# A change to a kernel

A Trainium2 kernel in raw Bass. Each change is traced through the code before it is run; then its result is given, and at the end why.

## The inputs

The reference program's inputs, by name, type and shape:

~~~text
x: float32 [4096, 512]
adj: float32 [4096, 4096]
L0_gnn_rel_pair_index: int32 [10000, 2]
L0_gnn_Wq: float32 [512, 512]
L0_gnn_bq: float32 [512]
L0_gnn_Wk: float32 [512, 512]
L0_gnn_bk: float32 [512]
L1_gnn_W: float32 [8, 512, 64]
L1_gnn_a1: float32 [8, 64]
L1_gnn_a2: float32 [8, 64]
L1_gnn_W1: float32 [256, 512]
L1_gnn_b1: float32 [256]
L1_gnn_W2: float32 [128, 256]
L1_gnn_b2: float32 [128]
L1_gnn_W3: float32 [256, 128]
L1_gnn_b3: float32 [256]
L1_gnn_W4: float32 [512, 256]
L1_gnn_b4: float32 [512]
~~~

## The kernel

This version passes the check below. Parts that the changes do not touch are left out, as marked.

~~~python
import concourse.bass as bass
from concourse import mybir
from contextlib import ExitStack
P = 128
N, F, H, DH = 4096, 512, 8, 64
NT, KF = N // P, F // P
RP, RC = 125, 80
RT = -(-RP * RC // P)
LIST = (RT + 1) * P
SEC, SECS = 512, N // 512
DS, NS = 256, N // 256
GT = 4
# ... lines 13 to 19 stand in the diff
CR = 16
DIAG, EPS = 1e-7, 1e-5
SHIFT = 34.0
BIG = 1.0e30
OFF = 16384.0
M1, M2, M3 = 256, 128, 256
f32, f16, i32, u8 = mybir.dt.float32, mybir.dt.float16, mybir.dt.int32, mybir.dt.uint8
ALU = mybir.AluOpType
ACT = mybir.ActivationFunctionType
AX = mybir.AxisListType.X
class Chain:
    def __init__(self, eng, sem, base=0):
        self.eng, self.sem, self.base, self.n = eng, sem, base, 0
    def then(self, ins):
        self.n += 1
        ins.then_inc(self.sem, 1)
        self.eng.wait_ge(self.sem, self.base + self.n)
def tiles_of(ap):
    return ap.rearrange("(t p) f -> p t f", p=P)
def stage(nc, ctx, of):
    sems = []
    def give_back():
        nc.clear_and_free_semaphores(sems)
        nc.all_engine_barrier()
    ctx.callback(give_back)
    def sb(name, shape, dt=f32):
        return ctx.enter_context(nc.sbuf_tensor(f"{of}_{name}", shape, dt))
    def ps(name, shape):
        return ctx.enter_context(nc.psum_tensor(f"{of}_{name}", shape, f32))
    def sem(name):
        sems.append(nc.alloc_semaphore(f"{of}_{name}"))
        return sems[-1]
    return sb, ps, sem
class Kept:
    pass
def make_kept(nc, ctx):
    k = Kept()
    def sb(name, shape, dt=f32):
        return ctx.enter_context(nc.sbuf_tensor(name, shape, dt))
# ... lines 59 to 61 left out
    k.before = sb("before", [P, P])
    k.ones = sb("ones", [P, P])
    k.w = sb("w", [P, KF, F])
    k.wa = sb("wa", [P, KF, 2 * H])
    k.scale = sb("scale", [P, 2])
    k.deg = sb("deg", [P, NT])
    k.nlist = sb("nlist", [P, 1], i32)
# ... lines 69 to 74 stand in the diff
    k.rel_d = dram("rel_d", [N, F])
    k.stats_d = dram("stats_d", [N, SR])
    k.coef_d = dram("coef_d", [N, CR])
    k.list_d = dram("list_d", [LIST, 1])
    k.tot_d = dram("tot_d", [1, P])
    k.x1_d = dram("x1_d", [N, F])
    k.trow_d = dram("trow_d", [H, N])
    k.empty_d = dram("empty_d", [N, 1])
    k.bcol_d = dram("bcol_d", [1, F])
    return k
def split_features(nc, k, ins, xs):
    with ExitStack() as ctx:
        sb, ps, sem = stage(nc, ctx, "split")
# ... lines 88 to 99 left out
        block = ctx.enter_context(nc.Block())
        @block.sync
        def _(sp):
            sp.dma_start(k.w[:, :, :], ins["W"].rearrange("(t p) f -> p t f", p=P)).then_inc(w_in, 16)
            sp.dma_start(a_row[:, 0, :], ins["a1"].broadcast_to([P, F])).then_inc(w_in, 16)
            sp.dma_start(a_row[:, 1, :], ins["a2"].broadcast_to([P, F])).then_inc(w_in, 16)
            for i in range(PIECES):
                sp.dma_start(x_sb[:, CH * i:CH * (i + 1), :],
                             tiles_of(ins["x"])[:, CH * i:CH * (i + 1), :]).then_inc(x_in[i], 16)
            sp.dma_start(k.ident[:, :], ins["ident"]).then_inc(const_in, 16)
            sp.dma_start(k.before[:, :], ins["before"]).then_inc(const_in, 16)
            sp.wait_ge(const_in, 32)
        @block.vector
        def _(dve):
# ... lines 114 to 130 left out
            nc.vector.tensor_reduce(own_max[:, :], part_max[:, :], AX, ALU.max).then_inc(own_ready, 1)
# ... lines 132 to 137 left out
            nc.vector.tensor_scalar(k.scale[:, 1:2].bitcast(i32), exponent[:, :],
                                    float(-(14 << 23)), None, ALU.add).then_inc(scale_ready, 1)
# ... lines 140 to 148 left out
        def _(gp):
            gp.wait_ge(own_ready, 1)
            nc.gpsimd.partition_all_reduce(all_max[:, :], own_max[:, :], P,
                                           bass.bass_isa.ReduceOp.max).then_inc(max_ready, 1)
        @block.scalar
        def _(act):
            act.wait_ge(scale_ready, 1)
            for i in range(PIECES):
                nc.scalar.activation(xs[:, CH * i:CH * (i + 1), 0:F], x_sb[:, CH * i:CH * (i + 1), :], ACT.Copy,
                                     scale=k.scale[:, 0:1]).then_inc(high_ready, 1)
def neighbour_sums(nc, k, ins, xs, key_row):
    with ExitStack() as ctx:
        sb, ps, sem = stage(nc, ctx, "sums")
        R = 4
# ... lines 163 to 168 left out
        blank = sb("blank", [P, LIST // P])
# ... lines 170 to 190 left out
        pool_step, gate, dve_step, keys_ready, sp_gate = sem("pool_step"), sem("gate"), sem("dve_step"), sem("keys_ready"), sem("sp_gate")
        flag_ld, tot_st, tot_ld, list_st, row_ld = (sem("flag_ld"), sem("tot_st"), sem("tot_ld"),
                                                    sem("list_st"), sem("row_ld"))
        block = ctx.enter_context(nc.Block())
        adj_t = tiles_of(ins["adj_t"])
        @block.sync
        def _(sp):
            sp.dma_start(pairs[:, :, :], ins["pairs"].rearrange("(p c) two -> p c two", p=RP)).then_inc(pairs_ld, 16)
            sp.sem_inc(agg_st, 16)
            def load(s, c):
                sp.wait_ge(cast_done, s * PIECES + c + 1)
                sp.sem_inc(sp_gate, 1)
                sp.dma_start(adj_in[:, c % R, :, :],
                             adj_t[:, CH * c:CH * (c + 1), bass.ds(s * SEC, SEC)]).then_inc(adj_ld[c % R], 16)
            def store_sums(s):
                sp.wait_ge(agg_ready, s + 2)
                sp.sem_inc(sp_gate, 1)
                sp.dma_start(tiles_of(k.agg_d)[:, bass.ds(s * 4, 4), :], agg[:, :, :]).then_inc(agg_st, 16)
# ... lines 209 to 216 left out
            sp.dma_start(k.list_d.rearrange("(p c) o -> p (c o)", p=P), blank[:, :]).then_inc(fills, 16)
# ... lines 218 to 227 left out
            sp.wait_ge(agg_st, 16 * (SECS + 1))
        @block.scalar
        def _(act):
            act.sem_inc(cast_done, R)
            with act.Fori(0, SECS) as s:
                for c in range(PIECES):
                    act.wait_ge(adj_ld[c % R], 16 * (2 * s + c // R + 1))
                    act.wait_ge(sums_done, s * PIECES + c + 1)
                    act.wait_ge(marked, s * PIECES + c + 1)
                    nc.scalar.activation(adj16[:, c % R, :, :], adj_in[:, c % R, :, :],
                                         ACT.Copy).then_inc(cast_done, 1)
# ... lines 239 to 285 left out
        def _(gp):
# ... lines 287 to 320 left out
            half = P // 2
# ... lines 322 to 373 left out
    got.earlier, got.count, got.index_f = sb("earlier", [P, P]), sb("count", [P, 1]), sb("index_f", [P, 1])
    return got
def relation_scores(nc, k, ins, key_row, att_all, weight_all):
    with ExitStack() as ctx:
        sb, ps, sem = stage(nc, ctx, "score")
# ... lines 379 to 407 left out
        dve_step, gate, blanks = sem("dve_step"), sem("gate"), sem("blanks")
        LINKS = 24
        block = ctx.enter_context(nc.Block())
        @block.sync
        def _(sp):
            sp.dma_start(wq[:, :, :], tiles_of(ins["wq_t"])).then_inc(w_ld, 16)
            sp.dma_start(wk[:, :, :], tiles_of(ins["wk_t"])).then_inc(w_ld, 16)
            sp.dma_start(bqk[:, 0, :], ins["bq"]).then_inc(w_ld, 16)
            sp.dma_start(bqk[:, 1, :], ins["bk"]).then_inc(w_ld, 16)
            sp.wait_ge(w_ld, 64)
            n = sp.value_load(k.nlist[0:1, 0:1], min_val=0, max_val=RP * RC)
            def tile(t):
                sp.wait_ge(tile_done, t + 1)
                sp.sem_inc(gate, 1)
                sp.dma_start(key_col[:, :], k.list_d[bass.ds(t * P, P), :]).then_inc(key_ld, 16)
            listed_tiles(sp, n, tile)
# ... lines 424 to 505 left out
        def _(act):
            act.wait_ge(blanks, 1)
            n = act.value_load(k.nlist[0:1, 0:1], min_val=0, max_val=RP * RC)
            def tile(t):
                act.wait_ge(turned, t + 1)
                nc.scalar.copy(xt_sub[:, :], ps_xs[:, :]).then_inc(turned_sb, 1)
                nc.scalar.copy(xt_obj[:, :], ps_xo[:, :]).then_inc(turned_sb, 1)
                act.wait_ge(qk_ready, t + 1)
                nc.scalar.copy(q_sb[:, :], ps_q[:, :]).then_inc(q_copied, 1)
                act.wait_ge(drop_ready, t + 1)
                nc.scalar.activation(ex[:, :, :], drop[:, :, :], ACT.Exp).then_inc(ex_ready, 1)
            listed_tiles(act, n, tile)
        @block.gpsimd
        def _(gp):
            gp.sem_inc(tile_done, 1)
            n = gp.value_load(k.nlist[0:1, 0:1], min_val=0, max_val=RP * RC)
            def tile(t):
# ... lines 523 to 531 left out
                gp.indirect_dma_start(k.stats_d, bass.IndirectOffsetOnAxis(ap=first_i[:, 0:1], axis=0), new[:, :],
                                      None, bounds_check=N - 1, oob_is_err=False).then_inc(new_st, 16)
# ... lines 534 to 536 left out
def node_coefficients(nc, k, ins, c_all, cx_all):
    with ExitStack() as ctx:
        sb, ps, sem = stage(nc, ctx, "coef")
# ... lines 540 to 545 left out
        rows = sb("rows", [P, NT, CR])
        diag_bias = sb("diag_bias", [P, 1])
        empty = sb("empty", [P, NT])
        st_ld, loop_ld, rows_st = sem("st_ld"), sem("loop_ld"), sem("rows_st")
        dve_step, ex_ready, bias_ready, rows_ready = sem("dve_step"), sem("ex_ready"), sem("bias_ready"), sem("rows_ready")
        block = ctx.enter_context(nc.Block())
        @block.sync
        def _(sp):
            sp.dma_start(stats[:, :, :], tiles_of(k.stats_d)).then_inc(st_ld, 16)
            sp.dma_start(loop[:, :], ins["adj_diag"]).then_inc(loop_ld, 16)
            sp.wait_ge(rows_ready, 1)
            sp.dma_start(tiles_of(k.coef_d), rows[:, :, :]).then_inc(rows_st, 16)
            sp.dma_start(k.empty_d.rearrange("(t p) o -> p (t o)", p=P), empty[:, :],
                         allow_slow_non_contiguous=True).then_inc(rows_st, 16)
            sp.wait_ge(rows_st, 32)
        @block.scalar
        def _(act):
            act.wait_ge(st_ld, 16)
            act.wait_ge(bias_ready, 1)
            nc.scalar.activation(ex0[:, :, :], stats[:, :, 0:H], ACT.Exp, scale=-1.0)
            nc.scalar.activation(exd[:, :, :], stats[:, :, 0:H], ACT.Exp, scale=-1.0,
                                 bias=diag_bias[:, 0:1]).then_inc(ex_ready, 1)
        @block.vector
        def _(dve):
# ... lines 570 to 583 left out
            nc.vector.tensor_copy(rows[:, :, 0:H], stats[:, :, 0:H]).then_inc(rows_ready, 1)
# ... lines 585 to 591 left out
def relation_values(nc, k, ins, att_all, weight_all):
    with ExitStack() as ctx:
        sb, ps, sem = stage(nc, ctx, "value")
# ... lines 595 to 601 left out
        rise, weight = sb("rise", [P, H]), sb("weight", [P, 1])
# ... lines 603 to 609 left out
        dve_step, gate = sem("dve_step"), sem("gate")
        LINKS = 16
        block = ctx.enter_context(nc.Block())
        @block.sync
        def _(sp):
            n = sp.value_load(k.nlist[0:1, 0:1], min_val=0, max_val=RP * RC)
            def tile(t):
                sp.wait_ge(tile_done, t + 1)
                sp.sem_inc(gate, 1)
                sp.dma_start(key_col[:, :], k.list_d[bass.ds(t * P, P), :]).then_inc(key_ld, 16)
            listed_tiles(sp, n, tile)
# ... lines 621 to 649 left out
        def _(pe):
            n = pe.value_load(k.nlist[0:1, 0:1], min_val=0, max_val=RP * RC)
            def tile(t):
                pe.wait_ge(diag_ready, t + 1)
                nc.tensor.matmul(ps_seg[:, 0:P], k.ones[:, :], diag[:, :], start=True,
                                 stop=True).then_inc(seg_ready, 1)
                pe.wait_ge(value_ready, t + 1)
                nc.tensor.matmul(ps_val[:, :], same[:, :], value[:, :], start=True,
                                 stop=True).then_inc(val_summed, 1)
            listed_tiles(pe, n, tile)
        @block.scalar
        def _(act):
            n = act.value_load(k.nlist[0:1, 0:1], min_val=0, max_val=RP * RC)
            def tile(t):
                act.wait_ge(drop_ready, t + 1)
                nc.scalar.activation(ex[:, :, :], drop[:, :, :], ACT.Exp).then_inc(ex_ready, 1)
            listed_tiles(act, n, tile)
        @block.gpsimd
        def _(gp):
            gp.sem_inc(tile_done, 1)
            n = gp.value_load(k.nlist[0:1, 0:1], min_val=0, max_val=RP * RC)
            def tile(t):
                gp.wait_ge(diag_ready, t + 1)
                gp.sem_inc(gate, 1)
                for rows, table, index in ((coef, k.coef_d, got.sub_i), (x_obj, ins["x"], got.obj_i),
                                           (rel_old, k.rel_d, got.sub_i)):
                    gp.indirect_dma_start(rows[:, :], None, table, bass.IndirectOffsetOnAxis(ap=index[:, 0:1], axis=0),
                                          bounds_check=N - 1, oob_is_err=False).then_inc(gath_ld, 16)
                gp.wait_ge(new_ready, t + 1)
                gp.sem_inc(gate, 1)
                gp.indirect_dma_start(k.rel_d, bass.IndirectOffsetOnAxis(ap=first_i[:, 0:1], axis=0), rel_new[:, :],
                                      None, bounds_check=N - 1, oob_is_err=False).then_inc(new_st, 16)
# ... lines 682 to 684 left out
def source_index(nc, k, ins, ls):
    with ExitStack() as ctx:
        sb, ps, sem = stage(nc, ctx, "index")
        upto = sb("upto", [P, P], f16)
        cum = sb("cum", [NT, NS, P])
        cnt, cnt16 = sb("cnt", [NT, NS]), sb("cnt16", [NT, NS], f16)
        excl = sb("excl", [NT, NS])
        one16 = sb("one16", [NT, P], f16)
# ... lines 693 to 698 stand in the diff
        ps_cum, ps_cnt = ps("ps_cum", [P, NS * P]), ps("ps_cnt", [P, 2, F])
        up_ready, cum_ps, cnt_ready, cnt_ps, sum_ready, diff_ps = (
            sem("up_ready"), sem("cum_ps"), sem("cnt_ready"), sem("cnt_ps"), sem("sum_ready"), sem("diff_ps"))
        iotas, dve_step, const_ld = sem("iotas"), sem("dve_step"), sem("const_ld")
        block = ctx.enter_context(nc.Block())
        @block.gpsimd
        def _(gp):
            nc.gpsimd.iota(slot_i[:, :], [[P, NT]], base=0, channel_multiplier=1)
            nc.gpsimd.iota(row_i[:, :], [[1, N]], base=0, channel_multiplier=0)
            nc.gpsimd.iota(sec_i[:, :], [[1, NS]], base=0, channel_multiplier=0).then_inc(iotas, 1)
        @block.sync
        def _(sp):
            sp.dma_start(ls.differ[:, :], ins["differ"]).then_inc(const_ld, 16)
            sp.dma_start(ls.tile_step[:, :], ins["tile_step"]).then_inc(const_ld, 16)
# ... lines 713 to 718 stand in the diff
                                        start=True, stop=True)
            last.then_inc(cum_ps, 1)
            pe.wait_ge(cnt_ready, 1)
# ... lines 722 to 728 left out
                                        start=True, stop=True)
            last.then_inc(diff_ps, 1)
        @block.vector
# ... lines 732 to 737 stand in the diff
            dve.wait_ge(iotas, 1)
            nc.vector.tensor_copy(ls.slot[:, :], slot_i[:, :])
            nc.vector.tensor_copy(ls.slot_row[:, :], row_i[:, :])
            nc.vector.tensor_copy(ls.sec_no[:, :], sec_i[:, :])
            dve.wait_ge(cum_ps, 1)
# ... lines 743 to 748 stand in the diff
            nc.vector.tensor_tensor(cum[:, :, :], sums, excl[:, :].unsqueeze(2).broadcast_to([NT, NS, P]),
                                    ALU.add).then_inc(sum_ready, 1)
            step.then(nc.vector.tensor_scalar(groups_i[:, :], ps_cnt[:, 1, 0:NS], float(GT * P - 1), None, ALU.add))
            step.then(nc.vector.tensor_single_scalar(groups_i[:, :], groups_i[:, :], (GT * P).bit_length() - 1,
                                                     ALU.arith_shift_right))
            step.then(nc.vector.tensor_scalar(groups_f[:, :], groups_i[:, :], float(MG), None, ALU.max))
# ... lines 755 to 771 left out
def section_groups(eng, k, s, group):
    both = eng.value_load(k.groups[0:1, bass.ds(s, 1)], min_val=MG, max_val=(NS - 1) * NT // GT * PACK + NT // GT)
    n = eng.snap(both % PACK, min_val=MG, max_val=NT // GT)
    first = eng.snap(both // PACK, min_val=0, max_val=(NS - 1) * NT // GT)
    for q in range(MG):
        group(q, first + q)
    with eng.If(n > MG):
        with eng.Fori(MG, NT // GT) as q:
            with eng.If(n > q):
                group(q, first + q)
def source_lists(nc, k, ls):
    with ExitStack() as ctx:
        sb, ps, sem = stage(nc, ctx, "list")
# ... lines 785 to 789 left out
        ones_ready, dve_step, gate = sem("ones_ready"), sem("dve_step"), sem("gate")
        found_kept = sem("found_kept")
        block = ctx.enter_context(nc.Block())
        @block.sync
        def _(sp):
            sp.wait_ge(k.rows_st, 16 * PIECES)
        @block.scalar
        def _(act):
            with act.Fori(0, NS) as s:
                def begin(q, g):
                    for b in range(GT):
                        act.wait_ge(chosen, GT * g + b + 1)
                        act.sem_inc(gate, 1)
                        nc.scalar.activation(begun[0:NT, b, :], ls.slot_row[:, bass.ds(q * GT * P + b * P, P)],
                                             ACT.Sign, bias=ls.lead[:, bass.ds(s, 1)]).then_inc(begun_ready, 1)
                section_groups(act, k, s, begin)
        @block.tensor
        def _(pe):
            pe.sem_inc(chosen, GT)
            pe.wait_ge(ones_ready, 1)
            with pe.Fori(0, NS) as s:
                def choose(q, g):
                    for b in range(GT):
                        pe.wait_ge(begun_ready, GT * g + b + 1)
                        pe.wait_ge(counted, GT * g + b + 1)
                        pe.sem_inc(gate, 1)
# ... lines 816 to 820 left out
        def _(dve):
            nc.vector.memset(begun[NT:TR, :, :], 1.0).then_inc(ones_ready, 1)
            dve.sem_inc(counted, GT)
            dve.sem_inc(found_kept, 1)
            with dve.Fori(0, NS) as s:
                def count(q, g):
                    dve.wait_ge(found_kept, g + 1)
                    for b in range(GT):
                        m = q * GT + b
                        dve.wait_ge(chosen, GT * g + b + 1 + GT)
# ... lines 831 to 834 left out
                    dve.wait_ge(dve_step, GT * (g + 1))
# ... lines 836 to 838 left out
def list_rows(nc, k, ls):
    with ExitStack() as ctx:
        sb, ps, sem = stage(nc, ctx, "rows")
        dve_step = sem("dve_step")
        block = ctx.enter_context(nc.Block())
        @block.vector
        def _(dve):
            step = Chain(dve, dve_step)
            step.then(nc.vector.tensor_tensor(ls.node[:, :, :], ls.node[:, :, :], ls.tile_node[:, :, :], ALU.add))
            nc.vector.tensor_copy(k.index[:, :, :, 0], ls.node[:, :, :])
            step.then(nc.vector.scalar_tensor_tensor(ls.node[:, :, :], ls.node[:, :, :], float(NS),
                                                     ls.sec_no[:, :].unsqueeze(2).broadcast_to([P, NS, NT]),
                                                     ALU.mult, ALU.add))
            nc.vector.tensor_scalar(k.index[:, :, :, 1], ls.node[:, :, :], float(N * NS - 1), None, ALU.min)
# ... lines 853 to 866 left out
def project_nodes(nc, k, ins, c_all, cx_all, row_all, sd_all, s_row, x_sum):
    with ExitStack() as ctx:
        sb, ps, sem = stage(nc, ctx, "node")
# ... lines 870 to 883 left out
        turned, turned_sb, projected, copied = sem("turned"), sem("turned_sb"), sem("projected"), sem("copied")
        dve_step, gate, pool_step = sem("dve_step"), sem("gate"), sem("pool_step")
        moments_ready, rstd_ready = sem("moments_ready"), sem("rstd_ready")
        LINKS = 3
        block = ctx.enter_context(nc.Block())
        @block.sync
        def _(sp):
            sp.sem_inc(x1_st[0], 16)
            sp.sem_inc(x1_st[1], 16)
            def load(t, b):
                sp.wait_ge(parts_used, t + 1)
                sp.sem_inc(gate, 1)
                for i, table in enumerate((k.agg_d, ins["x"], k.rel_d)):
                    sp.dma_start(parts[:, b, i, :], table[bass.ds(t * P, P), :]).then_inc(part_ld[b], 16)
            def store(t, b):
                sp.wait_ge(x1_ready, t + 1)
                sp.sem_inc(gate, 1)
                sp.dma_start(k.x1_d[bass.ds(t * P, P), :], x1[:, b, :]).then_inc(x1_st[b], 16)
# ... lines 902 to 912 left out
        def _(dve):
            dve.sem_inc(parts_used, 2)
            with dve.Fori(0, NT // 2) as pair:
                for b in range(2):
                    t = 2 * pair + b
                    step = Chain(dve, dve_step, t * LINKS)
                    dve.wait_ge(part_ld[b], 48 * (pair + 1))
# ... lines 920 to 929 left out
                    dve.wait_ge(x1_st[b], 16 * (pair + 1))
# ... lines 931 to 936 left out
        def _(gp):
            gp.sem_inc(x1_summed, 2)
            nc.gpsimd.memset(minus_half[:, :], -0.5)
            nc.gpsimd.memset(x_sum[:, :], 0.0).then_inc(pool_step, 1)
            gp.wait_ge(pool_step, 1)
            with gp.Fori(0, NT // 2) as pair:
                for b in range(2):
                    t = 2 * pair + b
                    gp.wait_ge(moments_ready, t + 1)
                    gp.sem_inc(gate, 1)
                    nc.gpsimd.tensor_scalar(rstd[:, b:b + 1], moments[:, b, 1:2], EPS, None,
                                            ALU.add).then_inc(pool_step, 1)
                    gp.wait_ge(pool_step, t + 2)
# ... lines 950 to 955 left out
        def _(pe):
# ... lines 957 to 963 left out
            def project(t, b):
                pe.wait_ge(turned_sb, t + 1)
                pe.wait_ge(copied, t + 1)
# ... lines 967 to 974 left out
            with pe.Fori(0, NT // 2 - 1) as pair:
                turn(2 * pair + 1, 1)
                project(2 * pair, 0)
                turn(2 * pair + 2, 0)
                project(2 * pair + 1, 1)
# ... lines 980 to 983 left out
        def _(act):
            act.sem_inc(copied, 2)
            def keep_turned(t, b):
                act.wait_ge(turned, t + 3)
# ... lines 988 to 994 stand in the diff
            keep_turned(0, 0)
            with act.Fori(0, NT // 2 - 1) as pair:
                keep_turned(2 * pair + 1, 1)
                keep_projected(2 * pair, 0)
                keep_turned(2 * pair + 2, 0)
                keep_projected(2 * pair + 1, 1)
# ... lines 1001 to 1003 left out
def attention_factors(nc, k, row_all, sd_all, s_row, x_sum, wh_sum):
    with ExitStack() as ctx:
        sb, ps, sem = stage(nc, ctx, "fact")
        d_own, d_max, d_col = sb("d_own", [P, H]), sb("d_max", [P, H]), sb("d_col", [H, 1])
        d_off = sb("d_off", [P, NT, H])
# ... lines 1009 to 1022 left out
        block = ctx.enter_context(nc.Block())
        @block.vector
        def _(dve):
# ... lines 1026 to 1028 left out
            nc.vector.tensor_reduce(d_own[:, :], sd_all[:, :, H:2 * H].rearrange("p t h -> p h t"), AX,
# ... lines 1030 to 1033 left out
            nc.vector.tensor_tensor(d_off[:, :, :], sd_all[:, :, H:2 * H],
                                    d_max[:, :].unsqueeze(1).broadcast_to([P, NT, H]),
                                    ALU.subtract).then_inc(off_ready, 1)
            dve.wait_ge(col_ready, 1)
            step.then(nc.vector.tensor_copy(d_col[:, :], ps_small[0:H, 0:1]))
            nc.vector.tensor_scalar(t_row[:, :], s_row[:, :], d_col[:, 0:1], 0.0, ALU.add,
                                    ALU.max).then_inc(z_ready, 1)
# ... lines 1041 to 1049 stand in the diff
                    v_fac[:, t:t + CH, :].unsqueeze(3).broadcast_to([P, CH, H, DH]), ALU.mult).then_inc(rows_ready, 1)
        @block.sync
        def _(sp):
            sp.wait_ge(shift_ready, 1)
            sp.dma_start(k.row_d[N:N + 1, :], no_row[:, :]).then_inc(no_row_st, 16)
            for t in range(0, NT, CH):
                sp.wait_ge(rows_ready, t // CH + 1)
                sp.dma_start(k.row_d[P * t:P * (t + CH), :].rearrange("(t p) f -> p t f", p=P),
                             row_all[:, t:t + CH, :]).then_inc(k.rows_st, 16)
            sp.wait_ge(no_row_st, 16)
        @block.gpsimd
        def _(gp):
            gp.wait_ge(own_ready, 1)
            nc.gpsimd.partition_all_reduce(d_max[:, :], d_own[:, :], P,
                                           bass.bass_isa.ReduceOp.max).then_inc(max_ready, 1)
        @block.tensor
        def _(pe):
            for f in range(KF):
                last = nc.tensor.matmul(ps_x[:, f:f + 1], x_sum[:, P * f:P * (f + 1)], k.ones[:, 0:1], start=True,
# ... lines 1069 to 1076 left out
            nc.tensor.matmul(ps_small[0:H, 0:1], d_max[0:1, :], k.ones[0:1, 0:1], start=True,
                             stop=True).then_inc(col_ready, 1)
        @block.scalar
        def _(act):
            act.wait_ge(shift_ready, 1)
# ... lines 1082 to 1088 stand in the diff
                                 bias=shift[0:H, 0:1]).then_inc(t_ready, 1)
            act.wait_ge(t_ready, 1)
            act.dma_start(k.trow_d, t_row[:, :]).then_inc(t_st, 16)
            act.wait_ge(t_st, 16)
def attend(nc, k, adj_rows, wh_sum, num_all, den_all):
    with ExitStack() as ctx:
        sb, ps, sem = stage(nc, ctx, "att")
        HALF = GT // 2
        index = sb("index", [P, 2, HALF, 2], i32)
# ... lines 1098 to 1146 stand in the diff
                            k.index[:, bass.ds(s, 1), bass.ds(q * GT + b, HALF), :]
                            .rearrange("p o t c -> p (o t) c")).then_inc(pool_step, 1)
                        gp.wait_ge(pool_step, 2 * g + half + 1)
                        gp.sem_inc(gate, 1)
                        for i in range(HALF):
                            gp.indirect_dma_start(edges[:, b + i, :], None, adj_rows,
# ... lines 1153 to 1194 stand in the diff
                                             start=first, stop=False)
                        for h in range(H):
                            at = 32 * (h % 4)
                            v = (DH + 1) * h + DH
                            last = nc.tensor.matmul(ps_den[h // 4][at:at + 32, 0:DS],
                                                    rows[:, b, v:v + 1].broadcast_to([P, 32]), weights[:, b, h, :],
# ... lines 1201 to 1227 stand in the diff
        den = sb("den", [P, 2, SEC])
        pick = sb("pick", [P, 4 * DH])
        low = sb("low", [P, 4, SEC])
        hid1, hid2, hid3 = sb("hid1", [P, 2, SEC]), sb("hid2", [P, SEC]), sb("hid3", [P, 2, SEC])
# ... lines 1232 to 1238 left out
        ps_spread = [ps(f"ps_spread{p}", [P, SEC]) for p in range(2)]
        ps_hid1 = [ps(f"ps_hid1{b}", [P, SEC]) for b in range(2)]
# ... lines 1241 to 1247 left out
        dve_step, pool_step, gate = sem("dve_step"), sem("pool_step"), sem("gate")
        moments_ready, rstd_ready, rstd_step = sem("moments_ready"), sem("rstd_ready"), sem("rstd_step")
        PARAMS = 9
        block = ctx.enter_context(nc.Block())
# ... lines 1252 to 1254 left out
        def _(sp):
            for dst, name in ((pick, "pick"), (b1, "b1"), (b2, "b2"), (b3, "b3"), (w3, "w3_t")):
                sp.dma_start(dst[:, :], ins[name]).then_inc(par_ld, 16)
            for dst, name in ((w1, "w1_t"), (w2, "w2_t"), (w4, "w4_t")):
                sp.dma_start(dst[:, :, :], tiles_of(ins[name])).then_inc(par_ld, 16)
            sp.dma_start(b4[:, :], ins["b4"].broadcast_to([P, F])).then_inc(par_ld, 16)
            with sp.Fori(0, SECS) as c:
                sp.wait_ge(y_part, 2 * c + 2)
                sp.sem_inc(gate, 1)
                sp.dma_start(base[:, :, :], tiles_of(k.x1_d)[:, bass.ds(4 * c, 4), :]).then_inc(x1_ld, 16)
        @block.vector
        def _(dve):
            dve.sem_inc(y_part, 2)
            def invert_sums(c):
                dve.wait_ge(den_spread, 2 * c + 2)
                nc.vector.reciprocal(den[:, :, :], den_all[:, :, cols(c)]).then_inc(den_ready, 1)
            def divide(c, half):
                dve.wait_ge(den_spread, 2 * c + half + 3)
                for p in range(2):
                    part = num_all[:, 2 * half + p, cols(c)]
                    last = nc.vector.tensor_tensor(part, part, ps_spread[p][:, :], ALU.mult)
                last.then_inc(ratio_ready, 1)
            def add_residual(c, half):
# ... lines 1278 to 1280 left out
                dve.wait_ge(y_mlp, 2 * c + half + 1)
# ... lines 1282 to 1285 left out
            def normalise(c):
# ... lines 1287 to 1291 left out
                dve.sem_inc(gate, 1)
# ... lines 1293 to 1330 left out
        def _(pe):
            pe.wait_ge(par_ld, 16 * PARAMS)
            pe.sem_inc(den_spread, 2)
            def spread_sums(c, half):
                pe.wait_ge(den_ready, c + 1)
                pe.wait_ge(ratio_ready, 2 * c + half + 1)
# ... lines 1337 to 1360 left out
            def output(c, half):
                pe.wait_ge(hid_ready, 3 * c + 3)
                pe.wait_ge(y_part, 2 * c + half + 2)
# ... lines 1364 to 1394 left out
        def _(act):
            act.wait_ge(par_ld, 16 * PARAMS)
            def elu(c):
# ... lines 1398 to 1400 left out
                part = num_all[:, :, cols(c)]
                nc.scalar.activation(low[:, :, :], part, ACT.Relu, scale=-1.0).then_inc(low_ready, 1)
                act.wait_ge(low_ready, c + 1)
                nc.scalar.activation(low[:, :, :], low[:, :, :], ACT.Exp, scale=-1.0)
                nc.scalar.activation(part, part, ACT.Relu).then_inc(exp_ready, 1)
            def hidden(c):
                act.wait_ge(mlp_ready, 3 * c + 1)
                nc.scalar.activation(hid1[:, 0, :], ps_hid1[0][:, :], ACT.Relu, bias=b1[:, 0:1])
                nc.scalar.activation(hid1[:, 1, :], ps_hid1[1][:, :], ACT.Relu, bias=b1[:, 1:2]).then_inc(hid_ready, 1)
                act.wait_ge(mlp_ready, 3 * c + 2)
                nc.scalar.activation(hid2[:, :], ps_hid23[0][:, :], ACT.Relu, bias=b2[:, 0:1]).then_inc(hid_ready, 1)
# ... lines 1412 to 1415 left out
                nc.scalar.activation(hid3[:, 1, :], ps_hid23[1][:, :], ACT.Relu, bias=b3[:, 1:2]).then_inc(hid_ready, 1)
# ... lines 1417 to 1424 left out
        def _(gp):
# ... lines 1426 to 1429 left out
            def finish_elu(c):
                gp.wait_ge(exp_ready, c + 1)
                gp.sem_inc(gate, 1)
                part = num_all[:, :, cols(c)]
                nc.gpsimd.tensor_scalar(low[:, :, :], low[:, :, :], -1.0, None, ALU.add).then_inc(pool_step, 1)
                gp.wait_ge(pool_step, c + 1)
                nc.gpsimd.tensor_tensor(part, part, low[:, :, :], ALU.add).then_inc(enc_ready, 1)
# ... lines 1437 to 1440 left out
            def end(c):
                gp.wait_ge(moments_ready, c + 1)
                gp.sem_inc(gate, 1)
# ... lines 1444 to 1447 left out
                gp.sem_inc(gate, 1)
                gp.dma_start(tiles_of(out)[:, bass.ds(4 * c, 4), :], y[:, :, :]).then_inc(out_st, 16)
# ... lines 1450 to 1460 left out
def build(nc, ins, out):
    with ExitStack() as ctx:
# ... lines 1463 to 1465 left out
        with nc.sbuf_tensor("key_row", [P, LIST], f32) as key_row:
            with nc.sbuf_tensor("xs", [P, NT, 2 * F], f16) as xs:
                split_features(nc, k, ins, xs)
                neighbour_sums(nc, k, ins, xs, key_row)
            with (nc.sbuf_tensor("att_all", [P, RT * H], f32) as att_all,
                  nc.sbuf_tensor("weight_all", [P, RT], f32) as weight_all):
# ... lines 1472 to 1474 left out
        wh_sum = ctx.enter_context(nc.sbuf_tensor("wh_sum", [1, F], f32))
        with nc.sbuf_tensor("row_all", [P, NT, ROW], f32) as row_all:
            with (nc.sbuf_tensor("sd_all", [P, NT, 2 * H], f32) as sd_all,
                  nc.sbuf_tensor("s_row", [H, N], f32) as s_row,
                  nc.sbuf_tensor("x_sum", [P, F], f32) as x_sum):
                project_nodes(nc, k, ins, c_all, cx_all, row_all, sd_all, s_row, x_sum)
                attention_factors(nc, k, row_all, sd_all, s_row, x_sum, wh_sum)
            with ExitStack() as lists:
                def sb(name, shape, dt=f32):
                    return lists.enter_context(nc.sbuf_tensor(f"lists_{name}", shape, dt))
                ls = make_lists(sb)
                source_index(nc, k, ins, ls)
                source_lists(nc, k, ls)
                list_rows(nc, k, ls)
        num_all = ctx.enter_context(nc.sbuf_tensor("num_all", [P, 4, N], f32))
# ... lines 1490 to 1495 stand in the diff
    "adj_t": lambda np, a: a["adj"].T,
    "adj_diag": lambda np, a: np.diagonal(a["adj"]).reshape(NT, P).T,
    "pairs": lambda np, a: a["L0_gnn_rel_pair_index"],
    "W": lambda np, a: a["L1_gnn_W"].transpose(1, 0, 2).reshape(F, H * DH),
# ... lines 1500 to 1536 left out
~~~

## The check

Each version is built for the chip and then run in the instruction-level simulator with its race detector on. The run must end, and the outputs must be finite and agree with the reference within bounds. A version can fail by a data race, a semaphore race, a deadlock, NaN or inf, wrong values, a read of memory that it has not written, or a refusal by the build. The simulator fills memory that was never written with NaN and refuses most reads of bytes that still belong to an earlier tile. The race detector takes semaphore waits and drains, with what follows from them, as order. Queue order serves between TensorE's matmuls and transposes, except in the row-tile case below; on another engine it does not order a compute instruction's write after an earlier compute instruction's read, whatever the distance. It also counts as data races, when nothing orders them, two engines on one PSUM bank and 32-partition quadrant, reads included; two matmuls from different row tiles of one tiling mode into one bank and quadrant; and two Pool instructions in which different Q7 cores both read or both write the same 16 partitions, the cores being counted from each operand's start partition. A wait on an engine's compute instruction covers its earlier compute instructions. Most reads of SBUF or PSUM bytes last written under another tensor's name are refused, padding included.

## Change 1, to the kernel above

~~~diff
--- before.py
+++ after.py
@@ -13,7 +13,8 @@
 TR = NT + 2
 PACK = 16
 MG = 3
-ROW = H * (DH + 1) + H
+GCOL = H * (DH + 1)
+ROW = GCOL + H + 1
 CH = 4
 PIECES = NT // CH
 SR = 32
@@ -69,6 +70,7 @@
     k.marks = sb("marks", [P, NS, NT], f16)
     k.groups = sb("groups", [P, NS], i32)
     k.index = sb("index", [P, NS, NT, 2], i32)
+    k.lonely = sb("lonely", [1, 1], i32)
     k.rows_st = ctx.enter_context(nc.semaphore("rows_st"))
     k.row_d = dram("row_d", [N + 1, ROW])
     k.agg_d = dram("agg_d", [N, F])
@@ -693,6 +695,8 @@
         slot_i, row_i, sec_i = sb("slot_i", [P, NT], i32), sb("row_i", [NT, N], i32), sb("sec_i", [P, NS], i32)
         total = sb("total", [P, NS])
         span = sb("span", [P, 2, NS])
+        alone, alone_sum = sb("alone", [P, NT]), sb("alone_sum", [P, 1])
+        ps_lone, alone_ready = ps("ps_lone", [P, F]), sem("alone_ready")
         rounded = sb("rounded", [TR, NS, P], f16)
         groups_i = sb("groups_i", [P, NS], i32)
         groups_f = sb("groups_f", [P, NS])
@@ -713,6 +717,8 @@
             sp.wait_ge(const_ld, 32)
         @block.tensor
         def _(pe):
+            pe.wait_ge(alone_ready, 1)
+            nc.tensor.matmul(ps_lone[0:1, 0:1], alone_sum[:, :], k.ones[:, 0:1], start=True, stop=True)
             pe.wait_ge(up_ready, 1)
             for s in range(NS):
                 last = nc.tensor.matmul(ps_cum[0:NT, P * s:P * (s + 1)], k.marks[:, s, :], upto[:, :],
@@ -732,6 +738,8 @@
         def _(dve):
             step = Chain(dve, dve_step)
             nc.vector.memset(one16[:, :], 1.0)
+            step.then(nc.vector.tensor_scalar(alone[:, :], k.deg[:, :], 0.0, None, ALU.is_equal))
+            nc.vector.tensor_reduce(alone_sum[:, :], alone[:, :], AX, ALU.add).then_inc(alone_ready, 1)
             nc.vector.memset(ls.node[:, :, :], float(P))
             nc.vector.memset(ls.tile_node[:, :, :], float(N - P))
             nc.vector.tensor_scalar(upto[:, :], k.before[:, :], -1.0, 1.0, ALU.mult, ALU.add).then_inc(up_ready, 1)
@@ -743,6 +751,7 @@
             sums = ps_cum[0:NT, :].rearrange("t (s p) -> t s p", p=P)
             nc.vector.tensor_copy(cnt16[:, :], sums[:, :, P - 1]).then_inc(cnt_ready, 1)
             step.then(nc.vector.tensor_copy(cnt[:, :], sums[:, :, P - 1]))
+            nc.vector.tensor_copy(k.lonely[:, :], ps_lone[0:1, 0:1])
             dve.wait_ge(cnt_ps, 1)
             step.then(nc.vector.tensor_tensor(excl[:, :], ps_cnt[0:NT, 0, 0:NS], cnt[:, :], ALU.subtract))
             nc.vector.tensor_scalar(ls.lead[:, :], excl[:, :], -1.0, 0.5, ALU.mult, ALU.add)
@@ -988,7 +997,7 @@
                 nc.scalar.copy(x1_t[:, b, :], ps_turn[b][:, :]).then_inc(turned_sb, 1)
             def keep_projected(t, b):
                 act.wait_ge(projected, t + 1)
-                nc.scalar.copy(row_all[:, bass.ds(t, 1), 0:H * (DH + 1)].rearrange("p o (h d) -> p (o h) d", d=DH + 1)[:, :, 0:DH],
+                nc.scalar.copy(row_all[:, bass.ds(t, 1), 0:GCOL].rearrange("p o (h d) -> p (o h) d", d=DH + 1)[:, :, 0:DH],
                                ps_wh[b][:, :].rearrange("p (h d) -> p h d", d=DH))
                 nc.scalar.copy(sd_all[:, bass.ds(t, 1), :].rearrange("p o h -> p (o h)"), ps_sd[b][:, 0:2 * H])
                 nc.scalar.copy(s_row[:, bass.ds(t * P, P)], ps_srow[b][0:H, 0:P]).then_inc(copied, 1)
@@ -1041,9 +1050,10 @@
             dve.wait_ge(sum_ready, 1)
             nc.vector.tensor_copy(wh_sum[:, :], ps_sum[0:1, :])
             dve.wait_ge(v_ready, 1)
-            v_rows = row_all[:, :, 0:H * (DH + 1)].rearrange("p t (h d) -> p t h d", d=DH + 1)
+            v_rows = row_all[:, :, 0:GCOL].rearrange("p t (h d) -> p t h d", d=DH + 1)
             nc.vector.tensor_copy(v_rows[:, :, :, DH], v_fac[:, :, :])
             dve.wait_ge(g_ready, 1)
+            nc.vector.tensor_scalar(row_all[:, :, ROW - 1], row_all[:, :, ROW - 2], -1.0, None, ALU.mult)
             for t in range(0, NT, CH):
                 nc.vector.tensor_tensor(
                     v_rows[:, t:t + CH, :, 0:DH], v_rows[:, t:t + CH, :, 0:DH],
@@ -1082,7 +1092,7 @@
             act.wait_ge(off_ready, 1)
             nc.scalar.activation(v_fac[:, :, :], d_off[:, :, :], ACT.Exp, scale=0.2,
                                  bias=shift[:, 0:1]).then_inc(v_ready, 1)
-            nc.scalar.activation(row_all[:, :, H * (DH + 1):ROW], d_off[:, :, :], ACT.Exp, scale=0.8,
+            nc.scalar.activation(row_all[:, :, GCOL:GCOL + H], d_off[:, :, :], ACT.Exp, scale=0.8,
                                  bias=shift[:, 0:1]).then_inc(g_ready, 1)
             act.wait_ge(z_ready, 1)
             nc.scalar.activation(t_row[:, :], t_row[:, :], ACT.Exp, scale=-0.8,
@@ -1098,49 +1108,53 @@
         rows = sb("rows", [P, GT, ROW])
         edges = sb("edges", [P, GT, DS])
         t_bc = sb("t_bc", [P, 2, H, DS])
-        empty = sb("empty", [1, DS])
-        n_row = sb("n_row", [1, 32])
+        higher = sb("higher", [P, GT, DS])
         weights = sb("weights", [P, GT, H, DS])
+        nothing = sb("nothing", [1, DS], f16)
         ps_num = [ps(f"ps_num{p}", [P, F]) for p in range(H // 2)]
         ps_den = [ps(f"ps_den{p}", [P, F]) for p in range(H // 4)]
         rows_ld = [sem(f"rows_ld{b}") for b in range(GT)]
         edges_ld = [sem(f"edges_ld{b}") for b in range(GT)]
-        made, used, summed, copied = sem("made"), sem("used"), sem("summed"), sem("copied")
-        t_ld, empty_ld, n_ready, pool_step, gate = (sem("t_ld"), sem("empty_ld"), sem("n_ready"), sem("pool_step"),
-                                                    sem("gate"))
+        made, multiplied, used, summed, copied = (sem("made"), sem("multiplied"), sem("used"), sem("summed"),
+                                                  sem("copied"))
+        t_ld, pool_step, blank, gate = sem("t_ld"), sem("pool_step"), sem("blank"), sem("gate")
+        risen, higher_ready = sem("risen"), sem("higher_ready")
         block = ctx.enter_context(nc.Block())
-        def sections(eng, section):
-            with eng.Fori(0, NS // 2) as pair:
-                with eng.Fori(0, 2) as odd:
-                    section(2 * pair + odd, odd)
         @block.sync
         def _(sp):
             def load_t(s, odd):
                 sp.dma_start(t_bc[:, odd, :, :], k.trow_d[:, bass.ds(s * DS, DS)].unsqueeze(0)
                              .broadcast_to([P, H, DS])).then_inc(t_ld, 16)
-            def load_empty(s):
-                sp.dma_start(empty[:, :], k.empty_d.rearrange("n o -> o n")[:, bass.ds(s * DS, DS)]).then_inc(empty_ld, 16)
             load_t(0, 0)
-            load_empty(0)
             sp.wait_ge(t_ld, 16)
             load_t(1, 1)
             with sp.Fori(0, NS // 2 - 1) as pair:
                 for odd in range(2):
                     s = 2 * pair + 2 + odd
-                    sp.wait_ge(summed, s - 1)
+                    sp.wait_ge(copied, s)
+                    sp.sem_inc(gate, 1)
                     sp.wait_ge(t_ld, 16 * s)
                     sp.sem_inc(gate, 1)
-                    load_empty(s - 1)
                     load_t(s, odd)
-            sp.wait_ge(summed, NS - 1)
-            load_empty(NS - 1)
         @block.gpsimd
         def _(gp):
-            def section(s, odd):
+            def multiply(g, b):
+                gp.wait_ge(higher_ready, GT * g + b + 1 + GT)
+                gp.wait_ge(used, GT * g + b + 1 + GT)
+                gp.sem_inc(gate, 1)
+                nc.gpsimd.tensor_tensor(weights[:, b, H - 1, :], higher[:, b, :], edges[:, b, :],
+                                        ALU.mult).then_inc(multiplied, 1)
+            gp.sem_inc(multiplied, GT)
+            nc.gpsimd.memset(nothing[:, :], 0.0)
+            nc.gpsimd.memset(higher[:, HALF:GT, :], 0.0)
+            nc.gpsimd.memset(edges[:, HALF:GT, :], 0.0).then_inc(blank, 1)
+            gp.wait_ge(blank, 1)
+            with gp.Fori(0, NS) as s:
                 def fetch(q, g):
                     for half in range(2):
                         b = HALF * half
                         gp.wait_ge(made, GT * g + b + HALF)
+                        gp.wait_ge(multiplied, GT * g + b + GT)
                         gp.sem_inc(gate, 1)
                         nc.gpsimd.tensor_copy(
                             index[:, half, :, :],
@@ -1153,42 +1167,81 @@
                                                   bass.IndirectOffsetOnAxis(ap=index[:, half, i, 1:2], axis=0),
                                                   bounds_check=N * NS - 1, oob_is_err=False).then_inc(edges_ld[b + i], 16)
                         for i in range(HALF):
-                            gp.wait_ge(used, GT * g + b + i + 1)
+                            gp.wait_ge(used, GT * g + b + i + 1 + GT)
                             gp.sem_inc(gate, 1)
                             gp.indirect_dma_start(rows[:, b + i, :], None, k.row_d,
                                                   bass.IndirectOffsetOnAxis(ap=index[:, half, i, 0:1], axis=0),
                                                   bounds_check=N, oob_is_err=False).then_inc(rows_ld[b + i], 16)
+                        for i in range(HALF):
+                            multiply(g - 1 + half, HALF * (1 - half) + i)
                 section_groups(gp, k, s, fetch)
-            sections(gp, section)
+            last = gp.value_load(k.groups[0:1, NS - 1:NS], min_val=MG, max_val=(NS - 1) * NT // GT * PACK + NT // GT)
+            end = gp.snap(last // PACK + last % PACK - 1, min_val=0, max_val=NS * NT // GT - 1)
+            for i in range(HALF):
+                multiply(end, HALF + i)
+        @block.scalar
+        def _(act):
+            act.sem_inc(copied, 1)
+            act.sem_inc(higher_ready, GT)
+            def copy_out(s):
+                act.wait_ge(summed, s + 1)
+                act.sem_inc(gate, 1)
+                for p in range(H // 2):
+                    nc.scalar.copy(num_all[:, p, bass.ds(s * DS, DS)], ps_num[p][:, 0:DS])
+                for p in range(H // 4):
+                    last = nc.scalar.copy(den_all[:, p, bass.ds(s * DS, DS)], ps_den[p][:, 0:DS])
+                last.then_inc(copied, 1)
+            def section(s, odd, copy_before):
+                act.wait_ge(t_ld, 16 * (s + 1))
+                def rise(q, g):
+                    for b in range(GT):
+                        act.wait_ge(edges_ld[b], 16 * (g + 1))
+                        act.wait_ge(rows_ld[b], 16 * (g + 1))
+                        act.wait_ge(multiplied, GT * g + b - 1 + GT)
+                        act.sem_inc(gate, 1)
+                        nc.scalar.activation(higher[:, b, :],
+                                             t_bc[:, bass.ds(odd, 1), H - 1, :].rearrange("p o i -> p (o i)"),
+                                             ACT.Relu, bias=rows[:, b, ROW - 1:ROW]).then_inc(risen, 1)
+                        act.wait_ge(risen, GT * g + b + 1)
+                        nc.scalar.activation(higher[:, b, :], higher[:, b, :], ACT.Identity,
+                                             bias=rows[:, b, ROW - 2:ROW - 1]).then_inc(higher_ready, 1)
+                        if copy_before and isinstance(q, int) and q == 0 and b == HALF - 1:
+                            copy_out(s - 1)
+                section_groups(act, k, s, rise)
+            section(0, 0, False)
+            with act.Fori(1, NS) as s:
+                section(s, act.snap(s % 2, min_val=0, max_val=1), True)
+            copy_out(NS - 1)
         @block.vector
         def _(dve):
-            nc.vector.memset(n_row[:, :], float(N)).then_inc(n_ready, 1)
             dve.sem_inc(made, GT)
-            def section(s, odd):
+            with dve.Fori(0, NS) as s:
+                odd = dve.snap(s % 2, min_val=0, max_val=1)
                 dve.wait_ge(t_ld, 16 * (s + 1))
                 def weigh(q, g):
                     for b in range(GT):
                         dve.wait_ge(edges_ld[b], 16 * (g + 1))
                         dve.wait_ge(rows_ld[b], 16 * (g + 1))
-                        dve.wait_ge(used, GT * g + b + 1)
-                        for h in range(H):
+                        dve.wait_ge(used, GT * g + b + 1 + GT)
+                        for h in range(H - 1):
                             last = nc.vector.scalar_tensor_tensor(
                                 weights[:, b, h, :], t_bc[:, bass.ds(odd, 1), h, :].rearrange("p o i -> p (o i)"),
-                                rows[:, b, ROW - H + h:ROW - H + h + 1], edges[:, b, :], ALU.max, ALU.mult)
+                                rows[:, b, GCOL + h:GCOL + h + 1], edges[:, b, :], ALU.max, ALU.mult)
                         last.then_inc(made, 1)
                 section_groups(dve, k, s, weigh)
-            sections(dve, section)
         @block.tensor
         def _(pe):
-            pe.sem_inc(used, GT)
-            pe.wait_ge(n_ready, 1)
-            def section(s, odd):
+            pe.sem_inc(used, 2 * GT)
+            pe.wait_ge(blank, 1)
+            with pe.Fori(0, NS) as s:
                 pe.wait_ge(copied, s + 1)
                 def add(q, g):
                     for b in range(GT):
                         first = isinstance(q, int) and q == 0 and b == 0
                         pe.wait_ge(made, GT * g + b + 1 + GT)
                         for h in range(H):
+                            if h == H - 1:
+                                pe.wait_ge(multiplied, GT * g + b + 1 + HALF + GT)
                             at = DH * (h % 2)
                             nc.tensor.matmul(ps_num[h // 2][at:at + DH, 0:DS],
                                              rows[:, b, (DH + 1) * h:(DH + 1) * h + DH], weights[:, b, h, :],
@@ -1201,27 +1254,60 @@
                                                     start=first, stop=False, tile_position=(0, at))
                         last.then_inc(used, 1)
                 section_groups(pe, k, s, add)
-                pe.wait_ge(empty_ld, 16 * (s + 1))
-                for h in range(H):
-                    at = DH * (h % 2)
-                    nc.tensor.matmul(ps_num[h // 2][at:at + DH, 0:DS], wh_sum[0:1, DH * h:DH * (h + 1)], empty[:, :],
-                                     start=False, stop=True)
-                for h in range(H):
-                    at = 32 * (h % 4)
-                    last = nc.tensor.matmul(ps_den[h // 4][at:at + 32, 0:DS], n_row[0:1, :], empty[:, :], start=False,
-                                            stop=True, tile_position=(0, at))
+                for sums in ps_num + ps_den:
+                    last = nc.tensor.matmul(sums[:, 0:DS], nothing[0:1, 0:P], nothing[0:1, :], start=False, stop=True)
                 last.then_inc(summed, 1)
-            sections(pe, section)
-        @block.scalar
-        def _(act):
-            act.sem_inc(copied, 1)
-            with act.Fori(0, NS) as s:
-                act.wait_ge(summed, s + 1)
-                for p in range(H // 2):
-                    nc.scalar.copy(num_all[:, p, bass.ds(s * DS, DS)], ps_num[p][:, 0:DS])
-                for p in range(H // 4):
-                    last = nc.scalar.copy(den_all[:, p, bass.ds(s * DS, DS)], ps_den[p][:, 0:DS])
-                last.then_inc(copied, 1)
+def lonely_nodes(nc, k, wh_sum, num_all, den_all):
+    with ExitStack() as ctx:
+        sb, ps, sem = stage(nc, ctx, "lone")
+        empty = sb("empty", [1, N])
+        flags = sb("flags", [1, SEC])
+        n_row = sb("n_row", [1, 32])
+        ps_num = [ps(f"ps_num{p}", [P, SEC]) for p in range(H // 2)]
+        ps_den = [ps(f"ps_den{p}", [P, SEC]) for p in range(H // 4)]
+        empty_ld, flags_ready, summed, added = sem("empty_ld"), sem("flags_ready"), sem("summed"), sem("added")
+        block = ctx.enter_context(nc.Block())
+        @block.sync
+        def _(sp):
+            lonely = sp.value_load(k.lonely[0:1, 0:1], min_val=0, max_val=N)
+            with sp.If(lonely > 0):
+                sp.dma_start(empty[:, :], k.empty_d.rearrange("n o -> o n")).then_inc(empty_ld, 16)
+                sp.wait_ge(empty_ld, 16)
+        @block.vector
+        def _(dve):
+            lonely = dve.value_load(k.lonely[0:1, 0:1], min_val=0, max_val=N)
+            with dve.If(lonely > 0):
+                dve.sem_inc(added, 1)
+                nc.vector.memset(n_row[:, :], float(N))
+                dve.wait_ge(empty_ld, 16)
+                with dve.Fori(0, SECS) as c:
+                    dve.wait_ge(summed, c + 1)
+                    nc.vector.tensor_copy(flags[:, :], empty[:, bass.ds(c * SEC, SEC)]).then_inc(flags_ready, 1)
+                    dve.wait_ge(summed, c + 2)
+                    for p in range(H // 2):
+                        part = num_all[:, p, bass.ds(c * SEC, SEC)]
+                        nc.vector.tensor_tensor(part, part, ps_num[p][:, :], ALU.add)
+                    for p in range(H // 4):
+                        part = den_all[:, p, bass.ds(c * SEC, SEC)]
+                        last = nc.vector.tensor_tensor(part, part, ps_den[p][:, :], ALU.add)
+                    last.then_inc(added, 1)
+        @block.tensor
+        def _(pe):
+            lonely = pe.value_load(k.lonely[0:1, 0:1], min_val=0, max_val=N)
+            with pe.If(lonely > 0):
+                pe.sem_inc(summed, 1)
+                with pe.Fori(0, SECS) as c:
+                    pe.wait_ge(flags_ready, c + 1)
+                    pe.wait_ge(added, c + 1)
+                    for h in range(H):
+                        at = DH * (h % 2)
+                        nc.tensor.matmul(ps_num[h // 2][at:at + DH, :], wh_sum[0:1, DH * h:DH * (h + 1)],
+                                         flags[:, :], start=True, stop=True)
+                    for h in range(H):
+                        at = 32 * (h % 4)
+                        last = nc.tensor.matmul(ps_den[h // 4][at:at + 32, :], n_row[0:1, :], flags[:, :],
+                                                start=True, stop=True, tile_position=(0, at))
+                    last.then_inc(summed, 1)
 def finish_nodes(nc, k, ins, num_all, den_all, out):
     with ExitStack() as ctx:
         sb, ps, sem = stage(nc, ctx, "fin")
@@ -1490,6 +1576,7 @@
         den_all = ctx.enter_context(nc.sbuf_tensor("den_all", [P, 2, N], f32))
         adj_rows = ins["adj_t"].rearrange("j (s i) -> (j s) i", i=DS)
         attend(nc, k, adj_rows, wh_sum, num_all, den_all)
+        lonely_nodes(nc, k, wh_sum, num_all, den_all)
         finish_nodes(nc, k, ins, num_all, den_all, out)
 _LAY = {
     "x": lambda np, a: a["x"],
~~~

### Trace

1. Hunks in order.
- Constants: `GCOL` = 520, `ROW` = 529 (was 528).
- `k.lonely` [1,1] i32.
- `source_index`: `alone`, `alone_sum`, `ps_lone`, `alone_ready`, one matmul, three DVE instructions.
- Projection copy: rename to `GCOL`.
- `attention_factors`: column 528 receives the negation of column 527; the Exp write is bounded to `GCOL:GCOL + H`.
- `attend`: head 7's weight moves to ACT (Relu, Identity) and Pool (multiply); ACT's copies move into its section loop; the group closes with a zero matmul; `empty` and `n_row` leave.
- `lonely_nodes`: new stage on three engines, under `If(lonely > 0)`.
- `build`: one call.

2. `source_index`: can PE read `alone_sum` early? `step.then` holds the reduce until `alone` is complete, and the reduce increments `alone_ready`, awaited by PE. DVE does this before any wait on PE, so no cycle. DVE reads `ps_lone` after `cum_ps`, whose matmul follows the lone one, so it is covered. PSUM: `ps_cum` 16·128·4 = 8 KiB, 4 banks; `ps_cnt` 2; `ps_lone` 1; 7 of 8. `k.lonely` is an fp32-to-i32 copy of an exact count. The writer of `k.deg` and the formula for `empty` are left out, so whether `deg == 0` covers every flagged node is not visible.

3. Row layout. Columns 520..527 hold g; `ROW - 2` = 527 is head 7. The negation stands after `dve.wait_ge(g_ready, 1)`, and later `rows_ready` increments on DVE cover it before the stores. `no_row` is defined in left-out lines; its full-width store is unchanged. Old `ROW - H + h` = 520+h equals new `GCOL + h`.

4. `multiplied` counts. It starts at 4; the first fetch, g=0 half 0, runs `multiply(-1, 2)` and `(-1, 3)`, giving 5 and 6. Then (0,0) gives 7, and generally (g,b) gives 4g+b+7. PE waits for `GT * g + b + 1 + HALF + GT` = 4g+b+7: exact. Do the dummies read unwritten memory? `higher[:, HALF:GT]` and `edges[:, HALF:GT]` are memset and `blank` is awaited first. Their waits are 3 and 4 on `higher_ready` (starts 4) and `used` (starts 8). They write `weights[:, 2..3, 7]`, which nothing reads until the true multiplies.

5. Overwriting `edges`. Group g=1, half 0 waits `made` ≥ 6, so DVE finished (0,1), and `multiplied` ≥ 8, which is (0,1). Half 1 at g=0 waits `multiplied` ≥ 6, both dummies finished, before the DMA replaces the zeros. Middle g=10, half 1: `multiplied` ≥ 46, and (9,3) gives 36+3+7 = 46. Both readers are finished.

6. Overwriting `higher`. ACT waits `GT * g + b - 1 + GT` = 4g+b+3, and (g-1,b) gives 4(g-1)+b+7, the same. At g=0, b=2 it needs 5, the first dummy. Between Relu and the in-place Identity stands `risen` ≥ 4g+b+1, one increment per tile. `higher_ready` reaches 4+4g+b+1, the value `multiply` awaits. Pool does not itself wait on `edges_ld`, but ACT did before `higher_ready`, so that order follows.

7. Overwriting `rows` and `weights`. `used` starts at 8 and (g,b) gives 4g+b+9. The waits for 4g+b+5 mean (g-1,b), which PE finished after `multiplied`, hence after ACT's bias reads, and after `made`. That serves the rows DMA, DVE's heads 0..6 and Pool's head 7. `index` is rewritten after `made`, and DVE had waited for both loads that consumed it.

8. Can Pool lock up? Fetch g half 0 needs `used` for (g-1,0) and (g-1,1), whose multiplies ran in fetch g-1 half 1. It then multiplies (g-1,2..3), whose operands were fetched earlier. Half 1 needs `used` (g-1,2..3), now possible, then multiplies (g,0..1) on rows just fetched. The tail runs `end` = first+n-1 with b=2,3; since n ≥ MG, that is the last group run. No cycle.

9. Section boundary. ACT runs `copy_out(s - 1)` after `higher_ready` of b=1 in q=0, waiting `summed` ≥ s. PE needs `multiplied` for (g-1,3), issued by Pool in half 0 of this same fetch, whose needs are older `higher_ready` values. PE's `copied` ≥ s+1 is met by `copy_out(s-1)` (1+s), so ACT's reads of the six banks end before PE's next `start`. For s=0 the initial 1 serves; `copy_out(NS - 1)` ends it.

10. `t_bc` reuse: s=2 waits `copied` ≥ 2, so section 0 was copied, so PE summed it, so DVE and ACT read every tile. `t_ld` ≥ 16·s keeps one load in flight. Section s needs `copy_out(s-2)`, which happens in section s-1's first group, so progress holds.

11. Operands. The Trainium skill's ScalarE page gives out = func(scale·in + bias) with a per-partition pointer bias and lists relu and identity-like functions as filler of every set; both new calls fit. Relu(t-g)+g equals max(t,g) within fp32 rounding relative to the larger term. Pool's `tensor_tensor` has only SBUF operands. The closing matmul is fp16 on both sides, K=1, M=128, 256 columns, one bank, row start 0. The PSUM page says a matmul without `first_mm` adds where bits are set; every quadrant and column 0:256 was written, so it adds zero. `nothing` is memset before `blank`, which PE awaits. Spelling the stop over 128 partitions where starts covered 64 or 32 is not shown to be refused.

12. `lonely_nodes`. `summed` and `added` start at 1. c=0: DVE copies flags at `summed` ≥ 1; PE runs at `flags_ready` 1 and `added` 1, then `summed` 2; DVE adds, `added` 2. c=7 ends with `summed` 9, which DVE awaits as c+2 = 9. `flags` is overwritten only after `summed` c+1, and PSUM only after `added` c+1. `n_row` precedes `flags_ready` on DVE. `empty` is loaded before the first copy. Each DVE add has one PSUM input. The three engines read one `k.lonely`, so they branch alike. Head placement, 64·(h%2) and 32·(h%4), matches the old closing matmuls.

13. Space: `attend` gains about 4.6 KiB (higher 4096, nothing 512, rows 16) less the removed flags; its visible large tiles, including `num_all` 64 KiB and `den_all` 32 KiB, sum near 160 KiB of about 208. `row_all` gains 128 bytes.

14. Weighing: no race, cycle or unwritten read was found. Remaining doubts are unseen `deg`/`empty`/`no_row` lines and the zero matmul over 128 partitions. The riskiest new access is Pool's write of `weights[:, b, H - 1, :]` against PE, closed by `gp.wait_ge(used, GT * g + b + 1 + GT)`. The forecast is a pass.

Verdict before the run: it passes the check (chance of passing: 82 in 100).

### Result

The version passed the check.

## Why change 1 passed

A near version failed with a data race:

~~~text
PsumBankConflict: PSUM bank conflict (core 0): Activation READ(att_ps_num0) and the earlier PE WRITE(att_ps_num0) both use PSUM bank 0, partitions 0-31, and nothing orders them: the earlier instruction is PE instruction #4317 and engine Activation is only synchronized with PE instructions through #4316.
Prior Instruction I-5139 :  PE Matmult out=[dt.float32@att_ps_num0_set:[[512, 128], [1, 256]]] in=[dt.float16@att_nothing_set:[[256, 1], [1, 256]], dt.float16@att_nothing_set:[[256, 1], [1, 128]]] start_tensor_calc=False stop_tensor_calc=True tile_size=(32, 128) tile_position=(0, 0) 
[cut]
~~~

From that version to this one:

~~~diff
--- before.py
+++ after.py
@@ -1116,5 +1116,6 @@
         rows_ld = [sem(f"rows_ld{b}") for b in range(GT)]
         edges_ld = [sem(f"edges_ld{b}") for b in range(GT)]
-        made, multiplied, used, copied = sem("made"), sem("multiplied"), sem("used"), sem("copied")
+        made, multiplied, used, summed, copied = (sem("made"), sem("multiplied"), sem("used"), sem("summed"),
+                                                  sem("copied"))
         t_ld, pool_step, blank, gate = sem("t_ld"), sem("pool_step"), sem("blank"), sem("gate")
         risen, higher_ready = sem("risen"), sem("higher_ready")
@@ -1183,6 +1184,6 @@
             act.sem_inc(copied, 1)
             act.sem_inc(higher_ready, GT)
-            def copy_out(s, groups):
-                act.wait_ge(used, GT * groups + 2 * GT)
+            def copy_out(s):
+                act.wait_ge(summed, s + 1)
                 act.sem_inc(gate, 1)
                 for p in range(H // 2):
@@ -1206,11 +1207,10 @@
                                              bias=rows[:, b, ROW - 2:ROW - 1]).then_inc(higher_ready, 1)
                         if copy_before and isinstance(q, int) and q == 0 and b == HALF - 1:
-                            copy_out(s - 1, g)
+                            copy_out(s - 1)
                 section_groups(act, k, s, rise)
             section(0, 0, False)
             with act.Fori(1, NS) as s:
                 section(s, act.snap(s % 2, min_val=0, max_val=1), True)
-            last = act.value_load(k.groups[0:1, NS - 1:NS], min_val=MG, max_val=(NS - 1) * NT // GT * PACK + NT // GT)
-            copy_out(NS - 1, act.snap(last // PACK + last % PACK, min_val=1, max_val=NS * NT // GT))
+            copy_out(NS - 1)
         @block.vector
         def _(dve):
@@ -1256,5 +1256,6 @@
                 section_groups(pe, k, s, add)
                 for sums in ps_num + ps_den:
-                    nc.tensor.matmul(sums[:, 0:DS], nothing[0:1, 0:P], nothing[0:1, :], start=False, stop=True)
+                    last = nc.tensor.matmul(sums[:, 0:DS], nothing[0:1, 0:P], nothing[0:1, :], start=False, stop=True)
+                last.then_inc(summed, 1)
 def lonely_nodes(nc, k, wh_sum, num_all, den_all):
     with ExitStack() as ctx:
~~~

The easiest place to break is the end of a section. PE closes the six banks with zero matmuls, `for sums in ps_num + ps_den:`, and ACT then reads the same banks in `copy_out`. This version keeps the final matmul of that loop as `last` and attaches `last.then_inc(summed, 1)`, and ACT waits `act.wait_ge(summed, s + 1)`. By the check's stated rule, a wait on an engine's compute instruction covers its earlier compute instructions, so one increment covers all six.

The near version had no increment on the closing matmuls. ACT waited `act.wait_ge(used, GT * groups + 2 * GT)`. `used` starts at 8 and each tile adds one, so `4 * groups + 8` means only that the last tile's matmuls ended. The message shows exactly that gap: PE #4317, a matmul from `att_nothing_set` into `att_ps_num0`, is unordered with Activation's read, which reaches only PE #4316.

The return direction is held by `pe.wait_ge(copied, s + 1)`. The deciding rule, that two engines may not use one bank and quadrant at once, stands in the message and in the Trainium skill's PSUM page. Adding zeros does not excuse the write. The chip was not run.

The trace in hindsight. The forecast was right. Step 9 decided it: ACT waits `summed` ≥ s before copying, and `copied` ≥ s+1 then releases PE. It did not quote `last.then_inc(summed, 1)` or check that this increment sits on the final closing matmul, the point the near version missed; step 14 ranked Pool's write of `weights` as riskier.

Step 13's "about 4.6 KiB" is false: 4096 + 512 + 16 = 4624 bytes, 4.5 KiB.

The pass settles step 11's doubt over the 128-partition zero matmul. For the check's inputs it also settles the doubts resting on left-out lines, `deg`, `empty` and `no_row`, in steps 2, 3 and 14, so far as the run reached them. Whether the `lonely > 0` branch ran is not shown.

To carry over. When a change adds closing matmuls to an accumulation and moves the PSUM read-out, check that the reader is ordered after the last of those matmuls, as by a wait for an increment on it, not only after the last tile before them, even if they add only zero.
